# A change to a kernel

A Trainium2 kernel in raw Bass. Each change is traced through the code before it is run; then its result is given, and at the end why.

## The inputs

The reference program's inputs, by name, type and shape:

~~~text
x: float32 [12500, 128]
src: int32 [412500]
dst: int32 [412500]
edge_attr_64: float32 [412500, 64]
L0_gnn_W_in: float32 [128, 128]
L0_gnn_b_in: float32 [128]
L0_gnn_W_out: float32 [128, 128]
L0_gnn_b_out: float32 [128]
L0_gnn_w_ih: float32 [384, 256]
L0_gnn_w_hh: float32 [384, 128]
L0_gnn_b_ih: float32 [384]
L0_gnn_b_hh: float32 [384]
L1_gnn_W1: float32 [320, 128]
L1_gnn_b1: float32 [128]
L1_gnn_W2: float32 [128, 128]
L1_gnn_b2: float32 [128]
L1_gnn_Wa: float32 [64, 1]
L1_gnn_ba: float32 [1]
~~~

## The kernel

This version passes the check below. Parts that the changes do not touch are left out, as marked.

~~~python
import concourse.bass as bass
from concourse import mybir
import numpy as np
F32 = mybir.dt.float32
I32 = mybir.dt.int32
BF16 = mybir.dt.bfloat16
ALU = mybir.AluOpType
ACT = mybir.ActivationFunctionType
AXX = mybir.AxisListType.X
P = 128
N, D, E, BOND = 12500, 128, 412500, 64
NB = -(-N // P)
# ... lines 13 to 16 left out
TP = 125
TT = E // TP
assert TP * TT == E and BK >= NB
RING = 16
HALF = RING // 2
QUAD = 4
# ... lines 23 to 52 left out
PT = 10
PIECES = 3 * D
XW = PIECES // 2
HEAD = 2
# ... lines 57 to 67 left out
XSLOTS = 7
WHOLE = TP // 16 * 16
RINGW = 10528
# ... lines 71 to 76 left out
DEEP = GRPS * HALF
LOOK = 2 * GRPS
# ... lines 79 to 81 left out
        self.engine, self.sem, self.base, self.turn, self.per, self.n = engine, sem, 0, 0, 0, 0
    def loop(self, turn, per):
        self.turn, self.per, self.n = turn, per, 0
# ... lines 85 to 87 left out
        self.turn, self.per, self.n = 0, 0, 0
# ... lines 89 to 105 left out
class Core:
    def __init__(self, nc, ins, out):
        self.nc, self.ins, self.out = nc, ins, out
        def sb(name, shape, dt=F32):
# ... lines 110 to 116 left out
        self.before = sb("before", [P, P], BF16)
        self.after = sb("after", [P, P], BF16)
# ... lines 119 to 132 left out
        self.run = sb("run", [P, 2 * (NB + 1)])
        self.small = sb("small", [P, 512])
# ... lines 135 to 138 left out
        self.ba = sb("ba", [P, 1])
        self.sum_out = self.p3_flat[:, 0:(NB + 1) * (D + 1)].rearrange("p (b d) -> p b d", d=D + 1)
        self.spare = self.p3_flat[:, (NB + 1) * (D + 1):(NB + 1) * XW]
        self.bank = [nc.alloc_psum_tensor(f"bank{n}", [P, 512], F32) for n in range(8)]
        self.iota_p = self.bank[7][:, 0:P]
        def dram(name, shape, dt=F32):
            return nc.dram_tensor(name, shape, dt).ap()
# ... lines 146 to 162 left out
        self.s_w = nc.alloc_semaphore("weights_in")
        self.s_acc0 = nc.alloc_semaphore("sums_zeroed")
    def part(self, first, words):
        return self.ring[:, first:first + words]
    def sem(self, name):
        self.stage_sems.append(self.nc.alloc_semaphore(name))
        return self.stage_sems[-1]
# ... lines 170 to 177 left out
def load_constants_and_count(c):
    nc, ins = c.nc, c.ins
# ... lines 180 to 188 left out
    after = scratch[:, 7000:7000 + TT // 2].bitcast(BF16)
# ... lines 190 to 320 left out
    part = lambda first, words: scratch[:, first:first + words]
# ... lines 322 to 380 left out
def sort_by_dst(c):
    nc = c.nc
    s_step, s_h, s_rank, s_pos = c.sem("sort_steps"), c.sem("sort_hot"), c.sem("sort_ranks"), c.sem("sort_positions")
    s_run, s_go, s_bond = c.sem("sort_run_in"), c.sem("sort_go"), c.sem("sort_bonds_in")
    s_sc, s_bsc = c.sems("sort_scattered", PT), c.sems("sort_bonds_scattered", PT)
    pairs = c.pairs()
    pair = c.small[0:TP, 0:2 * PT].bitcast(I32).rearrange("p (k b) -> p k b", k=PT)
# ... lines 388 to 393 left out
    tmp, junk = c.part(2 * TT + 1000, NB)[0:TP, :], c.part(2 * TT + 1200, NB)[0:TP, :]
    bond = c.part(2 * TT, PT * BOND)[0:TP, :]
    bonds = c.ins["bond"].rearrange("(p t) b -> p (t b)", p=TP)
    run = c.run[0:TP, 0:NB]
# ... lines 398 to 458 left out
def slot_values(c, engine, row, first, n, most=None):
# ... lines 460 to 464 left out
def list_ids_by_slot(c):
# ... lines 466 to 468 left out
    STEPS, W = SG // TRIO, TRIO * P
# ... lines 470 to 548 left out
def sum_in_first(c):
    nc = c.nc
    s_tab, s_ready, s_zero, s_go = c.sem("p_tables"), c.sem("p_iota"), c.sem("p_zeroed"), c.sem("p_go")
    s_ids, s_g = c.sems("p_ids_in", LOOK), c.sems("p_gathered", DEEP)
    s_hot, s_digits, s_agg, s_acc = c.sem("p_hot"), c.sem("p_digit_hot"), c.sem("p_summed"), c.sem("p_added")
    s_digits_read, s_counted, s_cross = c.sem("p_digits_read"), c.sem("p_counted"), c.sem("p_cross_copied")
    s_cnt, s_out = c.sem("p_counts"), c.sem("p_counts_out")
    s_x = c.sem("p_x_in")
    PAIRS, BANKS, W = HALF // 2, 4, D + 1
    TURNS_P = B_GROUP // LOOK
    gath = c.part(0, DEEP * W).rearrange("p (k r) -> p k r", k=DEEP)
    top = DEEP * W
# ... lines 561 to 574 left out
    with nc.Block() as block:
# ... lines 576 to 642 left out
        def _(act):
# ... lines 644 to 654 left out
            act.wait_ge(s_x, 32)
            act.wait_ge(c.s_xpad, 16)
        @block.gpsimd
        def _(pool):
            pool.wait_ge(s_zero, 2)
            with pool.Fori(0, TURNS_P) as i:
                for g in range(LOOK):
                    u = i * LOOK + g
                    pool.wait_ge(s_ids[g], 32 * i + 32)
                    pool.wait_ge(s_agg, u * PAIRS + PAIRS)
                    pool.sem_inc(s_go, 1)
# ... lines 666 to 672 left out
        def _(pe):
            pe.sem_inc(s_digits_read, 2)
            pe.sem_inc(s_agg, GRPS * PAIRS)
            pe.sem_inc(s_acc, 2 * BANKS)
            pe.wait_ge(s_zero, 2)
# ... lines 678 to 691 left out
            with pe.Fori(0, TURNS_P) as i:
                for g in range(LOOK):
                    u = i * LOOK + g
                    count(u, g)
                    pe.wait_ge(s_hot, u + 1)
                    for r in range(PAIRS):
# ... lines 698 to 703 left out
                        last.then_inc(s_agg, 1)
            blank(False).then_inc(s_counted, 1)
            pe.wait_ge(s_cross, 2)
            for s in range(2):
                for t in range(HALF):
                    last = nc.tensor.matmul(counts[:, s * HV:(s + 1) * HV], c.ident[0:HALF * HU, t * HU:(t + 1) * HU],
                                            cross_s[s][:, t * HV:(t + 1) * HV], start=(t == 0), stop=(t == HALF - 1),
                                            skip_group_check=True)
            last.then_inc(s_counted, 1)
def sort_records(c):
    nc = c.nc
    s_tab, s_run, s_first, s_go = c.sem("r_tables"), c.sem("r_run_in"), c.sem("r_first"), c.sem("r_go")
    s_ids, s_bond, s_sc = c.sems("r_ids_in", GRPS), c.sems("r_bonds_in", DEEP), c.sems("r_scattered", DEEP)
    s_hot, s_t, s_tc = c.sem("r_hot"), c.sem("r_turned"), c.sem("r_turned_copied")
    s_rank, s_read, s_x, s_xv, s_pos = (c.sem("r_ranks"), c.sem("r_ranks_read"), c.sem("r_x_done"),
# ... lines 719 to 721 left out
    top = DEEP * REC
# ... lines 723 to 732 left out
    junk = c.part(top, QUAD * BK1).rearrange("p (k b) -> p k b", k=QUAD)
# ... lines 734 to 736 left out
    run = c.run[0:1, :].rearrange("p (s b) -> p s b", s=2)
# ... lines 738 to 740 left out
    with nc.Block() as block:
        @block.sync
        def _(sp):
            for s in range(2):
                sp.dma_start(run[:, s, :], c.run_dram[1 + s:2 + s, 0:BK1]).then_inc(s_run, 16)
# ... lines 746 to 753 left out
            def load_bonds(u, g, turn):
                starts = slot_values(c, mybir.EngineType.SP, D_STARTS, u * HALF, HALF)
                for k, start in zip(range(g * HALF, (g + 1) * HALF), starts):
                    sp.wait_ge(s_sc[k], turn)
                    sp.dma_start(rec[:, k, HEAD:IDS], c.bond_d[bass.ds(start, P), :]).then_inc(s_bond[k], 16)
# ... lines 759 to 781 left out
        def _(dve):
            nc.vector.memset(rec[:, :, REC - 1], 1.0).then_inc(s_first, 1)
            dve.wait_ge(s_first, 1)
            def decode(i, g, ahead=0):
                u = i * GRPS + (GRPS * ahead + g)
                dve.wait_ge(s_ids[g], 16 * i + (16 * ahead + 16))
                dve.wait_ge(s_xv, u * 4)
                nc.vector.tensor_tensor(hot[g % 2], ids[g][:, 0, :].unsqueeze(2).to_broadcast([P, HALF, P]),
                                        c.iota_p.unsqueeze(1).to_broadcast([P, HALF, P]), ALU.is_equal).then_inc(s_hot, 1)
                nc.vector.tensor_tensor(hist[g % 2], ids[g][:, 1, :].bitcast(I32).unsqueeze(2).to_broadcast([P, HALF, BK1]),
                                        c.iota_p[:, 0:BK1].unsqueeze(1).to_broadcast([P, HALF, BK1]),
                                        ALU.is_equal).then_inc(s_hot, 1)
# ... lines 794 to 811 left out
        def _(pe):
            pe.sem_inc(s_xv, 4)
            pe.wait_ge(s_run, 32)
            def count(weights, j, q):
                hot_src = hist[q // 2 % 2][:, QUAD * q % HALF + j, :]
                return nc.tensor.matmul(ranks[:, j, :], weights[:, :], hot_src, start=False, stop=False,
                                        skip_group_check=True)
# ... lines 819 to 823 left out
            def turn_hot(i, q):
                pe.wait_ge(s_hot, i * QUADS + (2 * (q // 2) + 1))
                pe.wait_ge(s_tc, i * QUADS + (q + 1))
                for j in range(QUAD):
                    last = nc.tensor.transpose(turned[q % 2][:, j, :], hot[q // 2 % 2][:, QUAD * q % HALF + j, :], c.ident_b[:, :])
                last.then_inc(s_t, 1)
            def rank(i, q):
                pe.wait_ge(s_hot, i * QUADS + (2 * (q // 2) + 2))
# ... lines 832 to 842 left out
            def find(i, q):
                blocks = slot_values(c, mybir.EngineType.PE, D_BLOCKS, i * DEEP + QUAD * q, QUAD)
                pe.wait_ge(s_tc, i * QUADS + (q + 3))
                pe.wait_ge(s_xv, i * (2 * QUADS) + 2 * (q + 1))
                for j in range(QUAD):
                    x = c.p3_x[:, bass.ds(blocks[j], 1), :].rearrange("p o d -> p (o d)")
                    last = nc.tensor.matmul(found[q % 2][:, j, :], hot_t[q % 2][:, j, :], x, start=True, stop=True,
                                            skip_group_check=True)
                last.then_inc(s_x, 1)
            pe.sem_inc(s_tc, 2)
# ... lines 853 to 863 left out
        def _(act):
            def copy_hot(i, q):
                act.wait_ge(s_t, i * QUADS + (q + 1))
                nc.scalar.copy(hot_t[q % 2], turned[q % 2]).then_inc(s_tc, 1)
            copy_hot(0, 0)
            with act.Fori(0, TURNS_R) as i:
                for q in range(QUADS):
# ... lines 871 to 874 left out
                    act.wait_ge(s_hot, i * QUADS + (2 * (q // 2) + 2))
# ... lines 876 to 878 left out
                    act.wait_ge(s_x, i * QUADS + (q + 1))
                    nc.scalar.copy(rec[:, ks, XS:XS + D], found[q % 2]).then_inc(s_xv, 1)
        @block.gpsimd
        def _(pool):
            pool.wait_ge(s_first, 1)
            for s in range(2):
                with pool.Fori(s * (TURNS_R // 2), (s + 1) * (TURNS_R // 2)) as i:
                    for q in range(QUADS):
                        pool.wait_ge(s_pos, i * QUADS + (q + 1))
                        pool.wait_ge(s_xv, i * (2 * QUADS) + (2 * q + 6))
                        pool.sem_inc(s_go, 1)
# ... lines 890 to 895 left out
def sum_rest(c):
    nc = c.nc
    s_zero, s_step, s_go = c.sem("s_zeroed"), c.sem("s_steps"), c.sem("s_go")
# ... lines 899 to 902 left out
    PAIRS, IN_BANKS, W = HALF // 2, 2, D + 1
    GROUPS = ((0, 3), (3, QPS))
    gath = c.part(0, DEEP * W).rearrange("p (k r) -> p k r", k=DEEP)
    top = DEEP * W
# ... lines 907 to 916 left out
    with nc.Block() as block:
# ... lines 918 to 944 left out
        def _(dve):
            step = Chain(dve, s_step)
            nc.vector.memset(gath[:, :, D:W], 1.0).then_inc(s_zero, 1)
            nc.vector.memset(c.sum_out, 0.0).then_inc(s_zero, 1)
            dve.wait_ge(s_zero, 2)
            def prepare_in(i, g, ahead=0):
                a, b = g % 2 * HALF, (g % 2 + 1) * HALF
                dve.wait_ge(s_ids[g], 16 * i + (16 * ahead + 16))
                nc.vector.tensor_tensor(hot_in[:, a:b, :], ids[g][:, 1, :].unsqueeze(2).to_broadcast([P, HALF, P]),
                                        c.iota_p.unsqueeze(1).to_broadcast([P, HALF, P]), ALU.is_equal).then_inc(s_hot_in, 1)
            def prepare_out(i, g, h, ahead=0):
                a, b = GROUPS[h]
                lo = lo_out[:, a * QW:b * QW]
                dve.wait_ge(s_win[2 * (g % 2) + h], i * (8 * LOOK * (b - a)) + 16 * (b - a) * (LOOK // 2 * ahead + g // 2 + 1))
# ... lines 959 to 965 left out
            def add_in(u, r, blocks):
                dve.wait_ge(s_agg_in, u * PAIRS + (GRPS * PAIRS + r + 1))
                for k in range(2 * r, 2 * r + 2):
                    to = c.acc[:, bass.ds(blocks[k], 1), :].rearrange("p o d -> p (o d)")
                    dve.wait_ge(s_acc_in, u * HALF + (k + 2 * IN_BANKS))
                    nc.vector.tensor_tensor(to, in_bank[r % IN_BANKS][:, k % 2 * W:(k % 2 + 1) * W], to,
                                            ALU.add).then_inc(s_acc_in, 1)
            def add_out(u, j, blocks):
# ... lines 974 to 976 left out
                nc.vector.tensor_tensor(to, out_bank[j], to, ALU.add).then_inc(s_acc_out, 1)
# ... lines 978 to 980 left out
            with dve.Fori(0, QSTEPS // LOOK) as i:
                step.loop(i, LOOK * 2)
                for g in range(LOOK):
                    u, g1, ahead = i * LOOK + g, (g + 1) % LOOK, (g + 1) // LOOK
# ... lines 985 to 1001 left out
        def _(pool):
            pool.wait_ge(s_zero, 2)
            with pool.Fori(0, QSTEPS // LOOK) as i:
                for g in range(LOOK):
                    pool.wait_ge(s_ids[g], 16 * i + 16)
                    pool.wait_ge(s_agg_in, i * (LOOK * PAIRS) + PAIRS * (g + 1))
                    pool.sem_inc(s_go, 1)
# ... lines 1009 to 1015 left out
        def _(pe):
# ... lines 1017 to 1020 left out
            pe.wait_ge(s_zero, 2)
# ... lines 1022 to 1052 left out
def node_update(c):
    nc, ins = c.nc, c.ins
    s_go, s_tab, s_cnt, s_list, s_made, s_put = (c.sem("go3"), c.sem("n_tables"), c.sem("n_counts_in"), c.sem("n_list_steps"),
                                                 c.sem("n_tables_made"), c.sem("n_tables_out"))
    s_in, s_step, s_t, s_tc = c.sems("n_in", XSLOTS), c.sem("n_steps"), c.sem("n_transposed"), c.sem("n_copied")
    s_zero, s_col, s_fold, s_folded = c.sem("n_zeroed"), c.sem("n_bias_in"), c.sem("n_folds"), c.sem("n_folds_copied")
    s_bias, s_biases, s_rc, s_mean = c.sem("n_bias_pieces"), c.sems("n_bias_rows", 3), c.sem("n_counts"), c.sem("n_means")
    s_gate, s_sig, s_pre, s_tanh = c.sem("n_gates"), c.sem("n_sig"), c.sem("n_pre"), c.sem("n_tanh")
# ... lines 1061 to 1064 left out
    W = D + 1
    top = [0]
    def place(words, part=P, dt=F32):
# ... lines 1068 to 1077 left out
    bias, rest = place(4 * D, 3), place(4 * D, 3)
# ... lines 1079 to 1110 left out
    row = lambda n, width=D: c.rows[0:1, n * D:n * D + width]
    flat = lambda ap: ap.rearrange("p o d -> p (o d)")
    TURN, TURNS_N = 2 * XSLOTS, NB // (2 * XSLOTS)
    with nc.Block() as block:
        @block.sync
        def _(sp):
            sp.wait_ge(s_zero, 4)
            with nc.allow_non_contiguous_dma(reason="one value per partition"):
                sp.dma_start(col_in[:, 0:1], ins["b_in"]).then_inc(s_col, 16)
                sp.dma_start(col_out[:, 1:2], ins["b_out"]).then_inc(s_col, 16)
# ... lines 1121 to 1165 left out
        def _(dve):
            step = Chain(dve, s_step)
            nc.vector.memset(col_in, 0.0).then_inc(s_zero, 1)
            nc.vector.memset(col_out, 0.0).then_inc(s_zero, 1)
            nc.vector.memset(third, 0.0).then_inc(s_zero, 1)
            dve.wait_ge(s_zero, 3)
            nc.vector.memset(third[:, 2:3], 1.0).then_inc(s_zero, 1)
            nc.vector.memset(has, 1.0).then_inc(s_zero, 1)
            step.mark(nc.vector.tensor_scalar(rc_in, c.acc[:, :, D], 1.0, None, ALU.max))
            step.mark(nc.vector.tensor_scalar(rc_out, c.sum_out[:, :, D], 1.0, None, ALU.max))
            dve.wait_ge(s_zero, 5)
# ... lines 1177 to 1183 left out
            nc.vector.tensor_copy(c.weight(W_IH1, 3 * D), c.bank[0][:, 0:3 * D]).then_inc(s_folded, 1)
            nc.vector.tensor_copy(c.weight(W_IH2, 3 * D), c.bank[1][:, 0:3 * D]).then_inc(s_folded, 1)
            step.mark(nc.vector.tensor_copy(bias[:, 0:3 * D], c.bank[2][0:3, 0:3 * D]))
            step.link(nc.vector.tensor_copy(bias[:, 3 * D:4 * D], c.bank[3][0:3, 0:D]))
            nc.vector.tensor_copy(piece[0], bias).then_inc(s_bias, 1)
            nc.vector.tensor_copy(b1_piece[0], row(B_1)).then_inc(s_bias, 1)
            dve.wait_ge(s_bias, 2)
            step.mark(nc.vector.tensor_tensor(rest, bias, piece[0], ALU.subtract))
# ... lines 1192 to 1198 left out
            def gru(i, j):
# ... lines 1200 to 1202 left out
                step.link(nc.vector.tensor_tensor(t1, cand[n][:, 0:D], rz[n][:, 0:D], ALU.mult))
                nc.vector.tensor_tensor(t2, gates[n][:, 2 * D:3 * D], t1, ALU.add).then_inc(s_pre, 1)
                step.mark(nc.vector.scalar_tensor_tensor(keep, rz[n][:, D:2 * D], 1.0, x, ALU.add, ALU.mult))
                dve.wait_ge(s_tanh, b + 1)
                step.link(nc.vector.scalar_tensor_tensor(drop, rz[n][:, D:2 * D], 1.0, t3, ALU.subtract, ALU.mult))
                nc.vector.tensor_tensor(y, keep, drop, ALU.subtract).then_inc(s_y, 1)
                dve.wait_ge(s_y, b + 1)
                dve.sem_inc(s_go, 1)
                step.link(nc.vector.bn_stats(st, y))
                dve.sem_inc(s_go, 1)
# ... lines 1213 to 1224 left out
            nc.vector.tensor_scalar(rstd, mv[:, :, 1], 1e-5, None, ALU.add).then_inc(s_var, 1)
            dve.wait_ge(s_std, 1)
            step.link(nc.vector.reciprocal(rstd, rstd))
            def normalise(g):
# ... lines 1229 to 1232 left out
                for k, b in enumerate(blocks(g)):
                    nc.vector.tensor_scalar(h1[n][:, k * D:(k + 1) * D], nodes[:, b, :], mv[:, b, 0:1],
                                            rstd[:, b:b + 1], ALU.subtract, ALU.mult).then_inc(s_h, 1)
            listing = Chain(dve, s_list)
            def size_buckets():
# ... lines 1238 to 1241 left out
                listing.link(nc.vector.tensor_scalar(tiles, cnt, float(P - 1), None, ALU.add))
                listing.link(nc.vector.tensor_scalar(tiles, tiles, 7, None, ALU.logical_shift_right))
                listing.link(nc.vector.tensor_copy(tiles_f, tiles))
            def end_buckets():
                listing.mark(nc.vector.tensor_tensor_scan(ends, tiles_f, none, 0.0, ALU.add, ALU.add))
                listing.link(nc.vector.scalar_tensor_tensor(skip, tiles_f, -float(P), cnt, ALU.mult, ALU.add))
                listing.link(nc.vector.tensor_scalar(skip[:, BK - 1:BK], a_rows, -1.0, float(SIDE_ROWS), ALU.mult, ALU.add))
            def look_up(n):
# ... lines 1250 to 1256 left out
                listing.link(nc.vector.tensor_tensor(part, part, over(skip), ALU.mult))
                listing.link(nc.vector.reduce_sum(shift[:, a:b], part, AXX))
            def list_slots():
                listing.mark(nc.vector.scalar_tensor_tensor(first_row, c.slotno, float(P), shift, ALU.mult, ALU.add))
                listing.link(nc.vector.tensor_scalar(far, past, float(BK), -float(BK), ALU.is_ge, ALU.mult))
                listing.mark(nc.vector.tensor_tensor(past, past, far, ALU.add))
                listing.link(nc.vector.tensor_scalar(shift, first_row, -float(SIDE_ROWS), None, ALU.add))
                listing.link(nc.vector.tensor_scalar(far, shift, 0.0, float(1 << 20), ALU.is_lt, ALU.mult))
                listing.link(nc.vector.tensor_tensor(far, far, shift, ALU.add))
# ... lines 1266 to 1268 left out
                nc.vector.tensor_scalar(made[3], past, float(NB), float(P), ALU.min, ALU.mult).then_inc(s_made, 1)
# ... lines 1270 to 1280 left out
        def _(pe):
            pe.wait_ge(c.s_w, 15 * 16)
            pe.wait_ge(s_zero, 4)
            pe.wait_ge(s_col, 32)
            nc.tensor.matmul(c.bank[0][:, 0:3 * D], c.weight(W_IN), c.weight(W_IH1, 3 * D), start=True, stop=True)
            nc.tensor.matmul(c.bank[1][:, 0:3 * D], c.weight(W_OUT), c.weight(W_IH2, 3 * D), start=True, stop=True)
            nc.tensor.matmul(c.bank[2][:, 0:3 * D], col_in, c.weight(W_IH1, 3 * D), start=True, stop=False,
                             skip_group_check=True)
            nc.tensor.matmul(c.bank[2][:, 0:3 * D], col_out, c.weight(W_IH2, 3 * D), start=False, stop=False,
                             skip_group_check=True)
            nc.tensor.matmul(c.bank[2][:, 0:2 * D], third, row(B_HH, 2 * D), start=False, stop=False,
                             skip_group_check=True)
            nc.tensor.matmul(c.bank[2][:, 0:3 * D], third, row(B_IH, 3 * D), start=False, stop=True,
                             skip_group_check=True)
            nc.tensor.matmul(c.bank[3][:, 0:D], third, row(B_HH + 2), start=True, stop=True).then_inc(s_fold, 1)
            def transposes(i, j):
# ... lines 1297 to 1299 left out
                pe.wait_ge(s_tc, 2 * b + 2)
# ... lines 1301 to 1303 left out
                nc.tensor.matmul(turned[n][0:9, 3 * P:4 * P], has[:, bass.ds(b, 1), :, :].rearrange("p o c k -> p (o c k)"),
                                 c.ident_b[:, :], start=True, stop=True).then_inc(s_t, 1)
            pe.sem_inc(s_tc, 4)
            pe.sem_inc(s_pre, 2)
# ... lines 1308 to 1313 left out
            def gate(i, j):
                n, b = j % 2, i * TURN + j
                pe.wait_ge(s_pre, b + 1)
                pe.wait_ge(s_tc, 2 * b + 6)
                in_t, out_t, x_t = (m_t[n][:, k * P:(k + 1) * P] for k in range(3))
                nc.tensor.matmul(gates[n][:, 0:3 * D], in_t, c.weight(W_IH1, 3 * D), start=True, stop=False,
                                 skip_group_check=True)
                nc.tensor.matmul(gates[n][:, 0:3 * D], out_t, c.weight(W_IH2, 3 * D), start=False, stop=False,
                                 skip_group_check=True)
                nc.tensor.matmul(gates[n][:, 0:2 * D], x_t, c.weight(W_HH, 2 * D), start=False, stop=False,
                                 skip_group_check=True)
                nc.tensor.matmul(gates[n][:, 0:3 * D], has_t[n], rows9[:, 0:3 * D], start=False, stop=True,
                                 skip_group_check=True)
# ... lines 1327 to 1344 left out
            def products(g):
# ... lines 1346 to 1349 left out
                to_p, to_q = c.bank[2 + g % 2], c.bank[4 + g % 2]
                nc.tensor.matmul(by_block(to_p, g), c.ones[0:3, :], b1_rows.unsqueeze(1).to_broadcast([3, len(blocks(g)), D]),
                                 start=True, stop=False, skip_group_check=True)
                for k in range(len(blocks(g))):
                    cols = slice(k * D, (k + 1) * D)
                    nc.tensor.matmul(to_p[:, cols], hT[g % 2][:, cols], c.weight(W_1A), start=False,
                                     stop=(k == len(blocks(g)) - 1), skip_group_check=True)
                    last = nc.tensor.matmul(to_q[:, cols], hT[g % 2][:, cols], c.weight(W_1B), start=True, stop=True,
                                            skip_group_check=True)
# ... lines 1359 to 1365 left out
        def _(act):
            def scale(b, n):
                act.wait_ge(s_t, b + 1)
                for to, sums, rc in ((m_in[n], c.acc, rc_in), (m_out[n], c.sum_out, rc_out)):
                    nc.scalar.activation(to, flat(sums[:, bass.ds(b, 1), 0:D]), ACT.Copy,
                                         scale=rc[:, bass.ds(b, 1)]).then_inc(s_mean, 1)
            def copy(b, n):
                act.wait_ge(s_t, b + 3)
                act.wait_ge(s_gate, b + 1)
                nc.scalar.copy(m_t[n], turned[n][:, 0:3 * P]).then_inc(s_tc, 1)
                nc.scalar.copy(has_t[n], turned[n][0:9, 3 * P:4 * P]).then_inc(s_tc, 1)
            act.sem_inc(s_t, 2)
# ... lines 1378 to 1382 left out
            def gate(i, j, ahead):
                n, b = j % 2, i * TURN + j
                if ahead > 0:
                    copy(b + 1, 1 - n)
                if ahead > 1:
                    scale(b + 2, n)
                act.wait_ge(s_gate, b + 3)
                nc.scalar.activation(rz[n], gates[n][:, 0:2 * D], ACT.Sigmoid).then_inc(s_sig, 1)
                act.wait_ge(s_pre, b + 3)
# ... lines 1392 to 1404 left out
            def take_products(g):
                act.wait_ge(s_pq, g + 1)
                nc.scalar.copy(those(c.p3_x, g), by_block(c.bank[2 + g % 2], g)).then_inc(s_high, 1)
                if g >= 2:
                    act.wait_ge(s_qout[g % 2], 16 * (g // 2))
                nc.scalar.copy(q[g % 2][:, 0:size(g)], c.bank[4 + g % 2][:, 0:size(g)]).then_inc(s_q, 1)
            copy_h(0)
            for g in range(G):
                if g + 1 < G:
                    copy_h(g + 1)
                take_products(g)
def messages(c):
    nc, ins = c.nc, c.ins
    OCTS, PAIR, BANKS_M = 4, 2 * BOND, ((0, 3), (3, 6), (6, HALF))
    s_zero, s_wide, s_ld, s_g = c.sem("m_zeroed"), c.sem("m_wide_in"), c.sems("m_loaded", OCTS), c.sems("m_gathered", OCTS)
    s_idx, s_lo, s_hot, s_t, s_tc = (c.sem("m_index"), c.sem("m_local"), c.sem("m_onehot"), c.sem("m_transposed"),
# ... lines 1421 to 1427 stand in the diff
    beyond = c.p3_flat[:, (NB + 1) * D:(NB + 1) * XW]
    gath = [beyond[:, g * HALF * D:(g + 1) * HALF * D].rearrange("p (k d) -> p k d", d=D) for g in range(OCTS)]
    top = OCTS * HALF * D
    msg = [beyond[:, top + n * HALF * (D + 1):top + (n + 1) * HALF * (D + 1)].rearrange("p (k d) -> p k d", d=D + 1)
           for n in range(2)]
    assert top + 2 * HALF * (D + 1) <= (NB + 1) * (XW - D)
    edge = [c.part(g * HALF * EW, HALF * EW).rearrange("p (k r) -> p k r", r=2 * EW) for g in range(OCTS)]
    top = OCTS * HALF * EW
    onehot = [c.part(top + g * HALF * P, HALF * P).rearrange("p (k d) -> p k d", d=P) for g in range(OCTS)]
    top += OCTS * HALF * P
    hot_t = [c.part(top + n * HALF * P, HALF * P).rearrange("p (k d) -> p k d", d=P) for n in range(2)]
    top += 2 * HALF * P
# ... lines 1440 to 1462 stand in the diff
                    first_w = k % 2 * HEAD
                    sp.dma_start(to[:, k // 2, k % 2 * EW:(k % 2 + 1) * EW],
                                 c.edges[row // B_STARTS][bass.ds(starts[k], P), first_w:first_w + EW]).then_inc(sem, 16)
            with sp.Fori(0, B_FIRST) as i:
                for g in range(OCTS):
                    sp.wait_ge(s_t, i * OCTS + (g + T_0 - OCTS + 1))
                    load(edge[g], A_STARTS, i * OCTS + g, s_ld[g])
            sp.sem_inc(s_both, 1)
            with sp.Fori(0, A_LAST - B_FIRST) as j:
                for g in range(OCTS):
                    m = j * OCTS + (B_FIRST * OCTS + g)
                    sp.wait_ge(s_t, m + (T_0 - OCTS + 1))
                    load(edge[g], A_STARTS, m, s_ld[g])
                    sp.wait_ge(s_both, j * OCTS + (g + 1))
                    load(other, B_STARTS, m, s_alt)
            with sp.Fori(A_LAST, TURNS_M + 1) as i:
                for g in range(OCTS):
                    sp.wait_ge(s_t, i * OCTS + (g + T_0 - OCTS + 1))
                    load(edge[g], B_STARTS, i * OCTS + g, s_ld[g])
            for g in range(OCTS):
                sp.wait_ge(s_ld[g], ALL * (TURNS_M + 1))
            sp.wait_ge(s_alt, ALL * OCTS * (A_LAST - B_FIRST))
        @block.vector
        def _(dve):
# ... lines 1487 to 1494 stand in the diff
            def add_other(j, g):
                dve.wait_ge(s_alt, j * (ALL * OCTS) + ALL * (g + 1))
                nc.vector.tensor_tensor(edge[g], edge[g], other, ALU.add).then_inc(s_both, 1)
                dve.wait_ge(s_both, j * OCTS + (g + 2))
            def find(i, g, ahead=0, shared=None):
                dve.wait_ge(s_ld[g], ALL * i + ALL * (ahead + 1))
                if shared is not None:
                    add_other(shared, g)
                nc.vector.tensor_scalar(gidx[g].rearrange("p (k h) -> p k h", h=2), ids_of(g, 1), float(N - 1), None,
                                        ALU.min).then_inc(s_idx, 1)
                local = lo[g].rearrange("p (k h) -> p k h", h=2)
# ... lines 1506 to 1511 stand in the diff
                                        iota_w.unsqueeze(1).to_broadcast([P, HALF, P]), ALU.is_equal).then_inc(s_hot, 1)
            def add_gathered(i, g, ahead=0):
                for q in range(2):
                    dve.wait_ge(s_x, i * (2 * OCTS) + (X_0 + 2 * (ahead * OCTS + g) + q + 1))
                    dve.wait_ge(s_g[g], ALL * i + ALL * (ahead + 1))
                    rows = gath[g][:, QUAD * q:QUAD * (q + 1), :]
                    nc.vector.tensor_tensor(rows, x_bank[q][:, :].rearrange("p (k d) -> p k d", d=D), rows,
                                            ALU.add).then_inc(s_pre, 1)
            def add_sums(i, g):
                blocks = slot_values(c, mybir.EngineType.DVE, S_BLOCKS, i * (OCTS * HALF) + g * HALF, HALF)
                for r, (a, b) in enumerate(BANKS_M):
                    dve.wait_ge(s_agg, i * (3 * OCTS) + (AGG_0 + 3 * g + r + 1))
                    for k in range(a, b):
                        dst = c.acc[:, bass.ds(blocks[k], 1), :].rearrange("p o d -> p (o d)")
                        dve.wait_ge(s_acc, i * (OCTS * HALF) + (ACC_0 + g * HALF + k))
                        nc.vector.tensor_tensor(dst, sums[r][:, (k - a) * (D + 1):(k - a + 1) * (D + 1)], dst,
                                                ALU.add).then_inc(s_acc, 1)
# ... lines 1529 to 1546 stand in the diff
                body(j + (B_FIRST - 1), j)
            with dve.Fori(A_LAST - 1, TURNS_M) as i:
                body(i)
            dve.wait_ge(s_acc, ACC_0 + S_SLOTS)
        @block.gpsimd
        def _(pool):
            def gather(i, g):
                pool.wait_ge(s_idx, i * OCTS + (g + 1))
                pool.wait_ge(s_msg, i * (OCTS * HALF) + (MSG_0 - OCTS * HALF + HALF * (g + 1)))
                pool.sem_inc(s_go, 1)
                for k in range(HALF):
                    pool.indirect_dma_start(
                        out=gath[g][:, k, :], out_offset=None, in_=c.q_dram,
                        in_offset=bass.IndirectOffsetOnAxis(ap=gidx[g][:, k:k + 1], axis=0),
                    ).then_inc(s_g[g], 16)
            with pool.Fori(0, TURNS_M) as i:
                for g in range(OCTS):
                    gather(i, g)
# ... lines 1565 to 1575 stand in the diff
                pe.wait_ge(s_tc, i * (2 * OCTS) + (TC_0 + 2 * m))
                pe.wait_ge(s_ld[g], ALL * i + ALL * (ahead + 1))
                for k in range(HALF):
                    hot = onehot[g][:, k, :].bitcast(BF16).rearrange("p (d h) -> p d h", h=2)[:, :, 1]
                    nc.tensor.transpose(t_bank[:, k, :], hot, c.ident_b[:, :])
                for k in range(HALF // 2):
                    last = nc.tensor.transpose(b_bank[:, k, :], edge[g][:, k, HEAD:HEAD + 2 * BOND], c.ident)
                last.then_inc(s_t, 1)
            def products(i, g, ahead=0):
                m, n = ahead * OCTS + g, g % 2
                pe.wait_ge(s_tc, i * (2 * OCTS) + (TC_0 + 2 * m + 2))
                for q in range(2):
                    blocks = slot_values(c, mybir.EngineType.PE, S_BLOCKS, i * (OCTS * HALF) + (m * HALF + QUAD * q), QUAD)
                    pe.wait_ge(s_pre, i * (2 * OCTS) + (PRE_0 + 2 * m - 1 + q))
                    for r in range(2):
                        pair = 2 * q + r
                        nc.tensor.matmul(x_bank[q][:, r * 2 * D:(r + 1) * 2 * D], bond_t[n][:, pair, :], wide,
                                         start=True, stop=False, skip_group_check=True)
                        for j in range(2 * r, 2 * r + 2):
                            p = c.p3_x[:, bass.ds(blocks[j], 1), :].rearrange("p o d -> p (o d)")
# ... lines 1596 to 1607 stand in the diff
                    pe.wait_ge(s_msg, i * (OCTS * HALF) + (MSG_0 + g * HALF + b))
                    for k in range(a, b):
                        last = nc.tensor.matmul(sums[r][:, (k - a) * (D + 1):(k - a + 1) * (D + 1)], onehot[g][:, k, :],
                                                msg[g % 2][:, k, :], start=True, stop=True, skip_group_check=True)
                    last.then_inc(s_agg, 1)
            transposes(0, 0)
            transposes(0, 1)
            products(0, 0)
            with pe.Fori(0, TURNS_M) as i:
                for g in range(OCTS):
                    products(i, (g + 1) % OCTS, (g + 1) // OCTS)
                    transposes(i, (g + 2) % OCTS, (g + 2) // OCTS)
                    sum_up(i, g)
        @block.scalar
        def _(act):
            def copies(i, g, ahead=0):
# ... lines 1624 to 1639 stand in the diff
                        nc.scalar.activation(msg[n][:, k, 0:D], gath[g][:, k, :], ACT.Relu,
                                             scale=msg[n][:, k, D:D + 1]).then_inc(s_msg, 1)
            copies(0, 0)
            copies(0, 1)
            with act.Fori(0, TURNS_M) as i:
# ... lines 1645 to 1653 stand in the diff
    GROUPS_F = -(-NB // FOUR)
    CHUNKS = GROUPS_F // CHUNK
    assert CHUNKS * CHUNK == GROUPS_F
    HB = 14
    s_h, s_t, s_tc, s_m = c.sems("f_h_in", NB // HB), c.sem("f_turned"), c.sem("f_turned_copied"), c.sem("f_products")
    s_a, s_y, s_st, s_ag = c.sem("f_added"), c.sem("f_y"), c.sem("f_stats"), c.sem("f_moments")
    s_var, s_std, s_rec, s_nm = c.sem("f_var"), c.sem("f_std"), c.sem("f_rstd"), c.sem("f_shift")
    s_o, s_out = c.sem("f_norm"), c.sem("f_out")
    y = c.p3_flat[:, 0:NB * D].rearrange("p (b d) -> p b d", d=D)
    sums_t = [c.part(n * FOUR * P, FOUR * P) for n in range(2)]
    top = 2 * FOUR * P
    stats = [c.part(top + n * 32, 6 * FOUR).rearrange("p (j k) -> p j k", k=6) for n in range(2)]
    top += 64
    mv = c.part(top, 2 * NB).rearrange("p (b k) -> p b k", k=2)
    rstd, shift = c.part(top + 2 * NB, NB), c.part(top + 3 * NB, NB)
    turned, product = c.bank[0:2], c.bank[2:6]
# ... lines 1670 to 1672 left out
    with nc.Block() as block:
# ... lines 1674 to 1687 left out
        def _(pe):
            def transposes(g):
                if g >= 2:
                    pe.wait_ge(s_tc, g - 1)
                for j, b in enumerate(blocks(g)):
                    last = nc.tensor.transpose(turned[g % 2][:, j * P:(j + 1) * P], c.acc[:, b, 0:D], c.ident)
                last.then_inc(s_t, 1)
            for g in range(2):
                transposes(g)
            for g in range(GROUPS_F):
                pe.wait_ge(s_tc, g + 1)
                if g >= 4:
                    pe.wait_ge(s_a, g - 3)
                for j, b in enumerate(blocks(g)):
                    last = nc.tensor.matmul(product[g % 4][:, j * D:(j + 1) * D], sums_t[g % 2][:, j * P:(j + 1) * P],
                                            c.weight(W_2), start=True, stop=True, skip_group_check=True)
# ... lines 1704 to 1707 left out
        def _(act):
            def normalise(g):
                k = g // CHUNK
                act.wait_ge(s_nm, k + 1)
                for b in blocks(g):
                    nc.scalar.activation(y[:, b, :], y[:, b, :], ACT.Identity, scale=rstd[:, b:b + 1],
                                         bias=shift[:, b:b + 1]).then_inc(s_o, 1)
# ... lines 1715 to 1718 left out
            for g in range(GROUPS_F):
                act.wait_ge(s_t, g + 1)
# ... lines 1721 to 1723 left out
                nc.scalar.copy(sums_t[g % 2][:, 0:n], turned[g % 2][:, 0:n]).then_inc(s_tc, 1)
# ... lines 1725 to 1738 left out
        def _(dve):
            def add_h(g):
# ... lines 1741 to 1744 left out
                nc.vector.scalar_tensor_tensor(
                    y[:, b.start:b.stop, :], y[:, b.start:b.stop, :], 2.0,
                    product[g % 4][:, 0:len(b) * D].rearrange("p (b d) -> p b d", d=D), ALU.mult, ALU.add).then_inc(s_a, 1)
            def add_b2(g):
                dve.wait_ge(s_a, g + 1)
                for b in blocks(g):
                    nc.vector.scalar_tensor_tensor(y[:, b, :], c.b2[:, :], c.acc[:, b, D:D + 1], y[:, b, :],
                                                   ALU.mult, ALU.add).then_inc(s_y, 1)
# ... lines 1753 to 1758 left out
            def moments(g):
# ... lines 1760 to 1762 left out
                if g % CHUNK == CHUNK - 1:
                    k = g // CHUNK
                    dve.wait_ge(s_ag, upto(g))
                    nc.vector.tensor_scalar(rstd[:, chunk(k)], mv[:, chunk(k), 1], 1e-5, None, ALU.add).then_inc(s_var, 1)
            def invert(k):
# ... lines 1768 to 1770 left out
                nc.vector.scalar_tensor_tensor(shift[:, chunk(k)], mv[:, chunk(k), 0], -1.0, rstd[:, chunk(k)],
                                               ALU.mult, ALU.mult).then_inc(s_nm, 1)
# ... lines 1773 to 1785 left out
def build(nc, ins, out):
    c = Core(nc, ins, out)
# ... lines 1788 to 1794 left out
def kernel(x, src, dst, edge_attr_64, L0_gnn_W_in, L0_gnn_b_in, L0_gnn_W_out, L0_gnn_b_out, L0_gnn_w_ih,
# ... lines 1796 to 1805 left out
    arrays = {
# ... lines 1807 to 1809 left out
        "Wa": a(L1_gnn_Wa), "b_in": a(L0_gnn_b_in)[:, None], "b_out": a(L0_gnn_b_out)[:, None],
        "b_ih": a(L0_gnn_b_ih)[None], "b_hh": a(L0_gnn_b_hh)[None], "b1": a(L1_gnn_b1)[None],
        "b2": a(L1_gnn_b2)[None], "ba": a(L1_gnn_ba)[None],
    }
    nc = _bacc.Bacc("TRN2", target_bir_lowering=False, num_devices=1)
    given, ins = {}, {}
    for name, array in arrays.items():
        given[f"in_{name}"] = np.ascontiguousarray(array)
        ins[name] = nc.dram_tensor(f"in_{name}", array.shape, mybir.dt.from_np(array.dtype), kind="ExternalInput").ap()
    out = nc.dram_tensor("out_0", (N, D), F32, kind="ExternalOutput").ap()
    build(nc, ins, out)
    return _run(nc, [given], core_ids=[0]).results[0]["out_0"]
~~~

## The check

Each version is built for the chip and then run in the instruction-level simulator with its race detector on. The run must end, and the outputs must be finite and agree with the reference within bounds. A version can fail by a data race, a semaphore race, a deadlock, NaN or inf, wrong values, a read of memory that it has not written, or a refusal by the build. The simulator fills memory that was never written with NaN and refuses most reads of bytes that still belong to an earlier tile.

## Change 1, to the kernel above

~~~diff
--- before.py
+++ after.py
@@ -1421,7 +1421,7 @@
                                      c.sem("m_t_copied"))
     s_x, s_pre, s_w, s_msg, s_agg, s_acc = (c.sem("m_pre_done"), c.sem("m_pre_added"), c.sem("m_weights"), c.sem("m_msg"),
                                             c.sem("m_sum_done"), c.sem("m_added"))
-    s_go, s_wx, s_alt, s_both = c.sem("m_go"), c.sem("m_weights_done"), c.sem("m_other_loaded"), c.sem("m_other_added")
+    s_go, s_logit, s_alt, s_both = c.sem("m_go"), c.sem("m_logits"), c.sem("m_other_loaded"), c.sem("m_other_added")
     EW, TURNS_M = HEAD + BOND, S_BODIES
     assert OCTS * HALF == BODY
     ALL = 16 * HALF
@@ -1440,23 +1440,24 @@
     bond_t = [c.part(top + n * HALF // 2 * P, HALF // 2 * P).rearrange("p (k d) -> p k d", d=P) for n in range(2)]
     top += HALF * P
     wide = c.part(top, 2 * D)
-    wide_a = c.part(top + 2 * D, 2)
-    other = c.part(top + 2 * D + 2, HALF * EW).rearrange("p (k r) -> p k r", r=2 * EW)
-    assert top + 2 * D + 2 + HALF * EW <= RINGW
+    other = c.part(top + 2 * D, HALF * EW).rearrange("p (k r) -> p k r", r=2 * EW)
+    assert top + 2 * D + HALF * EW <= RINGW
     lo = [c.small[:, 8 * g:8 * g + 8] for g in range(OCTS)]
+    logit = [c.small[:, 128 + 8 * g:136 + 8 * g] for g in range(OCTS)]
+    junk = [c.small[:, 192 + n * BOND:192 + (n + 1) * BOND] for n in range(5)] + [c.run[:, n * BOND:(n + 1) * BOND] for n in range(3)]
+    wa_row = gath[0][:, 0, 0:BOND]
     gidx = [c.small[:, 64 + 8 * g:72 + 8 * g].bitcast(I32) for g in range(OCTS)]
     t_bank = c.bank[0][:, :].bitcast(BF16).rearrange("p (k d) -> p k d", d=P)
     b_bank = c.bank[1][:, :].rearrange("p (k d) -> p k d", d=P)
-    x_bank, w_bank, sums, iota_w = c.bank[2:4], c.bank[4][:, 0:HALF], c.bank[5:8], c.bank[4][:, P:2 * P]
-    X_0, T_0, TC_0, PRE_0, W_0, MSG_0, AGG_0, ACC_0 = 4, OCTS, 2, 2, 1, OCTS * HALF, 6, HALF
+    x_bank, wa, sums, iota_w = c.bank[2:4], c.bank[4][:, 0:BOND], c.bank[5:8], c.bank[4][:, P:2 * P]
+    X_0, T_0, TC_0, PRE_0, MSG_0, AGG_0, ACC_0 = 4, OCTS, 2, 2, OCTS * HALF, 6, HALF
     with nc.Block() as block:
         @block.sync
         def _(sp):
-            sp.wait_ge(s_zero, 5)
+            sp.wait_ge(s_zero, 4)
             for n in range(2):
                 sp.dma_start(wide[n * BOND:(n + 1) * BOND, n * D:(n + 1) * D], ins["W1c"]).then_inc(s_wide, 16)
-                with nc.allow_non_contiguous_dma(reason="one value per partition"):
-                    sp.dma_start(wide_a[n * BOND:(n + 1) * BOND, n:n + 1], ins["Wa"]).then_inc(s_wide, 16)
+            sp.dma_start(wa_row, ins["Wa"].rearrange("b o -> o b").to_broadcast([P, BOND])).then_inc(s_wide, 16)
             def load(to, row, m, sem):
                 starts = slot_values(c, mybir.EngineType.SP, row, m * HALF, HALF, most=SIDE_ROWS)
                 for k in range(HALF):
@@ -1487,8 +1488,10 @@
             nc.vector.memset(c.acc[:, :, :], 0.0).then_inc(s_zero, 1)
             nc.vector.memset(c.p3_x[:, NB, :], 0.0).then_inc(s_zero, 1)
             nc.vector.memset(wide, 0.0).then_inc(s_zero, 1)
-            nc.vector.memset(wide_a, 0.0).then_inc(s_zero, 1)
             nc.vector.tensor_copy(iota_w, c.iota).then_inc(s_zero, 1)
+            dve.wait_ge(s_zero, 4)
+            dve.wait_ge(s_wide, 48)
+            nc.vector.tensor_copy(wa, wa_row).then_inc(s_zero, 1)
             dve.wait_ge(s_zero, 5)
             def ids_of(g, n):
                 return edge[g][:, :, n:2 * EW:2 * EW - HEAD]
@@ -1506,6 +1509,14 @@
                 block = c.blk_s[:, bass.ds(i * (OCTS * HALF) + (ahead * OCTS + g) * HALF, HALF)]
                 nc.vector.tensor_tensor(local, ids_of(g, 0), block.rearrange("p (k h) -> p k h", h=2),
                                         ALU.subtract).then_inc(s_lo, 1)
+            def weigh(i, g, ahead=0):
+                if ahead or g:
+                    dve.wait_ge(s_logit, i * OCTS + (ahead * OCTS + g))
+                for k in range(HALF):
+                    first = HEAD + k % 2 * BOND
+                    last = nc.vector.tensor_tensor_reduce(junk[k], wa, edge[g][:, k // 2, first:first + BOND], 1.0, 0.0, ALU.mult,
+                                                          ALU.add, logit[g][:, k:k + 1])
+                last.then_inc(s_logit, 1)
             def mark_src(i, g, ahead=0):
                 dve.wait_ge(s_lo, i * OCTS + (ahead * OCTS + g + 1))
                 nc.vector.tensor_tensor(onehot[g], lo[g].unsqueeze(2).to_broadcast([P, HALF, P]),
@@ -1529,18 +1540,20 @@
             for g in range(3):
                 find(0, g)
             for g in range(2):
+                weigh(0, g)
                 mark_src(0, g)
             add_gathered(0, 0)
-            dve.wait_ge(s_w, W_0 + 1)
+            weigh(0, 2)
             mark_src(0, 2)
             find(0, 3)
+            weigh(0, 3)
             def body(i, shared=None):
                 for g in range(OCTS):
                     add_gathered(i, (g + 1) % OCTS, (g + 1) // OCTS)
-                    dve.wait_ge(s_w, i * OCTS + (W_0 + g + 2))
                     mark_src(i, (g + 3) % OCTS, (g + 3) // OCTS)
                     find(i, g, 1, shared)
                     add_sums(i, g)
+                    weigh(i, g, 1)
             with dve.Fori(0, B_FIRST - 1) as i:
                 body(i)
             with dve.Fori(0, A_LAST - B_FIRST) as j:
@@ -1565,11 +1578,11 @@
             gather(TURNS_M, 0)
         @block.tensor
         def _(pe):
-            for sem, first in ((s_x, X_0), (s_t, T_0), (s_tc, TC_0), (s_pre, PRE_0), (s_w, W_0), (s_msg, MSG_0),
+            for sem, first in ((s_x, X_0), (s_t, T_0), (s_tc, TC_0), (s_pre, PRE_0), (s_msg, MSG_0),
                                (s_agg, AGG_0), (s_acc, ACC_0)):
                 pe.sem_inc(sem, first)
             pe.wait_ge(s_zero, 5)
-            pe.wait_ge(s_wide, 64)
+            pe.wait_ge(s_wide, 48)
             def transposes(i, g, ahead=0):
                 m = ahead * OCTS + g
                 pe.wait_ge(s_hot, i * OCTS + (m + 1))
@@ -1596,12 +1609,6 @@
                             last = nc.tensor.matmul(x_bank[q][:, j * D:(j + 1) * D], hot_t[n][:, QUAD * q + j, :], p,
                                                     start=False, stop=True, skip_group_check=True)
                     last.then_inc(s_x, 1)
-                pe.wait_ge(s_w, i * OCTS + (W_0 + m))
-                pe.wait_ge(s_hot, i * OCTS + (m + 2))
-                for pair in range(HALF // 2):
-                    last = nc.tensor.matmul(w_bank[:, 2 * pair:2 * pair + 2], bond_t[n][:, pair, :], wide_a, start=True,
-                                            stop=True, skip_group_check=True)
-                last.then_inc(s_wx, 1)
             def sum_up(i, g):
                 for r, (a, b) in enumerate(BANKS_M):
                     pe.wait_ge(s_acc, i * (OCTS * HALF) + (ACC_0 - HALF + g * HALF + b))
@@ -1624,16 +1631,14 @@
                 m, n = ahead * OCTS + g, g % 2
                 act.wait_ge(s_t, i * OCTS + (T_0 + m + 1))
                 act.wait_ge(s_x, i * (2 * OCTS) + (X_0 - 2 + 2 * m))
-                if m >= 2:
-                    act.wait_ge(s_wx, i * OCTS + (m - 1))
                 nc.scalar.copy(hot_t[n], t_bank).then_inc(s_tc, 1)
                 nc.scalar.copy(bond_t[n], b_bank).then_inc(s_tc, 1)
             def message(i, g):
                 n = g % 2
                 act.wait_ge(s_agg, i * (3 * OCTS) + (AGG_0 - 3 + 3 * g))
-                act.wait_ge(s_wx, i * OCTS + (g + 1))
-                nc.scalar.activation(msg[n][:, :, D], w_bank, ACT.Sigmoid, bias=c.ba[:, :]).then_inc(s_w, 1)
-                act.wait_ge(s_w, i * OCTS + (W_0 + g + 1))
+                act.wait_ge(s_logit, i * OCTS + (g + 1))
+                nc.scalar.activation(msg[n][:, :, D], logit[g], ACT.Sigmoid, bias=c.ba[:, :]).then_inc(s_w, 1)
+                act.wait_ge(s_w, i * OCTS + (g + 1))
                 for q in range(2):
                     act.wait_ge(s_pre, i * (2 * OCTS) + (PRE_0 + 2 * g + q + 1))
                     for k in range(QUAD * q, QUAD * (q + 1)):
@@ -1645,9 +1650,6 @@
                 for g in range(OCTS):
                     message(i, g)
                     copies(i, (g + 2) % OCTS, (g + 2) // OCTS)
-            act.wait_ge(s_agg, AGG_0 + 3 * OCTS * TURNS_M - 3)
-            act.wait_ge(s_wx, TURNS_M * OCTS + 1)
-            nc.scalar.activation(msg[0][:, :, D], w_bank, ACT.Sigmoid, bias=c.ba[:, :]).then_inc(s_w, 1)
 def finish(c):
     nc = c.nc
     FOUR, CHUNK = 4, 5
~~~

### Trace

1. The hunks in order.
 - Names: `s_wx` becomes `s_logit`.
 - Layout: `wide_a` goes, `other` moves down two words; `logit`, `junk` (in `c.small` and `c.run`) and `wa_row` (in `gath[0]`) are new; bank 4 columns 0:64 become `wa`; `W_0` goes.
 - SP: waits for `s_zero` 4 and issues one broadcast load of `Wa`.
 - DVE set-up: copies `wa_row` to `wa`.
 - `weigh`: eight `tensor_tensor_reduce` per group.
 - DVE schedule: the `s_w` waits go and `weigh` calls appear.
 - PE: no `s_w` preset, `s_wide` 48, the weight matmuls and their waits go.
 - ACT: the `s_wx` waits go, the sigmoid reads `logit[g]`, the tail goes.

2. Space. `edge` ends at 4·8·66 = 2112, `onehot` at 6208, `hot_t` at 8256, `bond_t` at 9280, `wide` at 9536 and `other` at 9536 + 528 = 10064, within `RINGW` = 10528. In `c.small`, `lo` holds 0:32, `gidx` 64:96, `logit` 128:160, and five `junk` rows 192:512, which ends exactly at 512. Three more rows take `c.run` 0:192, and `c.run` has 2·99 = 198 words. Nothing printed in this stage uses those bytes otherwise.

3. Does the start-up sequence count right? DVE increments `s_zero` after `acc`, `p3_x`, `wide` and `iota_w`, which makes 4. SP waits for 4, then issues two `W1c` loads and `wa_row`, 3·16 = 48. DVE waits for `s_zero` 4 and `s_wide` 48, copies `wa`, and reaches 5; PE waits for 5 and 48. SP needs nothing that follows the DVE's wait, so there is no cycle. Each wait takes the full sum, so the shared `s_wide` is unambiguous.

4. `wa_row` lies in `gath[0]`, which the gathers also write. Could `gather(0, 0)` land before the copy has read it? Its `s_msg` wait is for 32 − 32 + 8 = 8, satisfied by the preset of 32. Its `s_idx` wait is for 1, from `find(0, 0)`, which DVE issues after `dve.wait_ge(s_zero, 5)`. That wait includes the copy. The two uses are ordered.

5. Operands of `tensor_tensor_reduce`: `wa` is [128, 64] in PSUM, the bond slice [128, 64] in SBUF, the result in SBUF. The Trainium skill's PSUM page allows a VectorE instruction one tensor input from PSUM, and there is one. All start at partition 0. The argument order (output, two inputs, scale, start value, two ops, accumulator) is consistent; the Trainium skill does not say how the builder names them.

6. Are the columns right? For even k SP loads `first_w` = 0, so head occupies 0:2 and bond 2:66. For odd k, `first_w` = 2 places bond at 66:130 and ids at 130:132. `first = HEAD + k % 2 * BOND` gives 2 or 66, both matching. The logit order by k matches `msg[n][:, :, D]`, [128, 8] on both sides.

7. Bank 4 formerly had PE writing, ACT reading and DVE reading. Now `wa` and `iota_w` are both written and read by DVE alone. The removed `s_w` and `s_hot` waits that held the three apart have no conflict left in this bank.

8. Did those removed waits also protect something else? `mark_src` of m overwrites `onehot` of m − 4; `add_sums` of m − 4 came earlier and waited for all three `s_agg` counts, after PE's transposes and sums. For `bond_t[n]` in `copies`, ACT's wait 4 − 2 + 2m equals `s_x` after `products(m − 2)`, 4 + 2(m − 1). The remaining matmul readers of `bond_t` are inside that count. Both buffers remain protected.

9. `edge[g]` gains a reader. SP reloads it after the transpose of the previous turn's m. That transpose waits for `s_hot` m + 1 from `mark_src(m)`. Order on DVE: before the loop `weigh(0,0)`, `mark_src(0,0)`, `weigh(0,1)`, `mark_src(0,1)`, `weigh(0,2)`, `mark_src(0,2)`, `weigh(0,3)`. In body i, step g marks 4i+g+3 and ends with weighing 4i+4+g, so step g+1 marks what step g weighed. For i = 5, g = 0: mark 23, weigh 24; then g = 1 marks 24. The weighing is always in front, and the skill's PSUM page makes the VectorE queue strict FIFO. FIFO issue alone does not state completion. However, each instruction's pipeline drains before the next starts, per the Vector page's account of DRAIN, so the reads are over when the later mark completes.

10. First availability: `find` of the same m waits for `s_ld[g]` and always precedes `weigh`. In the shared section `add_other` waits for its own `s_both`, so the sum is visible before weighing.

11. `logit[g]` as ACT input: `message(i, g)` waits for 4i+g+1, reached by the last reduce of weigh m = 4i+g. Overwriting by `weigh(i, g, 1)` follows `add_sums(i, g)`, which waits for `s_agg`; PE's sums waited for `s_msg`, and those activations followed `s_w` m + 1, after the sigmoid read. `junk` and earlier columns: weigh m waits for `s_logit` = m, every former one, so reused rows are ordered. `s_w` now starts at 0, and the wait m + 1 fits without `W_0`.

12. Cycle check on the first trip. `message(0,0)` needs `weigh(0,0)`, already issued; `add_gathered(0,0)` needs `products(0,0)`; `products(0,1)` needs `s_pre` 3 from it; `transposes(0,2)` needs `mark_src(0,2)`. `weigh` waits only on DVE's own earlier increments. Nothing loops back.

13. The tail. The last `weigh` is behind the last `add_sums`, and ACT now ends on `copies(TURNS_M, 1)`; no printed wait covers either. Could `finish` collide? It uses `c.part` words up to 1024 + 64 + 4·98 = 1480, while `edge[3]` is 1584:2112 and `hot_t[1]` and `bond_t[1]` lie far above. No memory overlap follows. How the block's end treats the late increments is not shown in the printed code. PE's final `products` are ahead of `sum_up`, which DVE awaits.

14. The counts, orders and operands examined all close. The riskiest new access is `weigh` reading `edge[g]` against SP's reload, closed by `weigh` standing before `mark_src` and by `pe.wait_ge(s_hot, i * OCTS + (m + 1))`. The remaining doubts are the unawaited tail and the reduce instruction's acceptance by the build. A pass is forecast.

Verdict before the run: it passes the check (chance of passing: 80 in 100).

### Result

The version passed the check.

## Why change 1 passed

A near version failed with a data race:

~~~text
RaceCondition: Single-core race (core 0)
WRITE(small) without proper synchronization with prior op WRITE(small) which is DVE instruction #16000, but this WRITE is only synchronized with DVE instructions through #15993.
Prior Instruction I-15763 : DVE TENSOR_TENSOR_REDUCE out=[dt.float32@small_set+192:[[512, 128], [1, 64]], dt.float32@small_set+128:[[512, 128], [1, 1]]] in=[dt.float32@bank4_set:[[512, 128], [1, 64]], dt.float32@ring_set+2:[[10528, 128], [1, 64]], 0, 1] isa_opcode=174 verify=True op_name=TENSOR_TENSOR_REDUCE rd1_en=True subdim=0 shape=CustomDveShape.TTSS imm2=0.0 row=1 perf_max=0 stateful=False 
[cut]
~~~

From that version to this one:

~~~diff
--- before.py
+++ after.py
@@ -1445,5 +1445,6 @@
     lo = [c.small[:, 8 * g:8 * g + 8] for g in range(OCTS)]
     logit = [c.small[:, 128 + 8 * g:136 + 8 * g] for g in range(OCTS)]
-    junk, wa_row = c.small[:, 192:192 + BOND], c.small[:, 320:320 + BOND]
+    junk = [c.small[:, 192 + n * BOND:192 + (n + 1) * BOND] for n in range(5)] + [c.run[:, n * BOND:(n + 1) * BOND] for n in range(3)]
+    wa_row = gath[0][:, 0, 0:BOND]
     gidx = [c.small[:, 64 + 8 * g:72 + 8 * g].bitcast(I32) for g in range(OCTS)]
     t_bank = c.bank[0][:, :].bitcast(BF16).rearrange("p (k d) -> p k d", d=P)
@@ -1510,7 +1511,9 @@
                                         ALU.subtract).then_inc(s_lo, 1)
             def weigh(i, g, ahead=0):
+                if ahead or g:
+                    dve.wait_ge(s_logit, i * OCTS + (ahead * OCTS + g))
                 for k in range(HALF):
                     first = HEAD + k % 2 * BOND
-                    last = nc.vector.tensor_tensor_reduce(junk, wa, edge[g][:, k // 2, first:first + BOND], 1.0, 0.0, ALU.mult,
+                    last = nc.vector.tensor_tensor_reduce(junk[k], wa, edge[g][:, k // 2, first:first + BOND], 1.0, 0.0, ALU.mult,
                                                           ALU.add, logit[g][:, k:k + 1])
                 last.then_inc(s_logit, 1)
~~~

The riskiest place is the scratch output of the new reduces, which nothing reads. In the near version all eight reduces of a `weigh` call, and every later call, wrote one row, `junk = c.small[:, 192:192 + BOND]`. The message's prior write is `small_set+192` with `small_set+128` and `ring_set+2`: the k = 0 reduce on `edge[0]`, DVE instruction #16000. The later write was synchronized only through #15993. It is not named; likely it is the k = 1 reduce of the same call.

Three edits differ. `junk[k]` gives each k its own row: five at `c.small` 192:512 and three at `c.run` 0:192, so no two reduces of one call share a row. `dve.wait_ge(s_logit, i * OCTS + (ahead * OCTS + g))` orders reuse between calls: call m waits for m increments, and the last reduce of each call gives one. The first call needs no wait. `wa_row` moved to `gath[0]` because `small` 320:384 became a row; step 4's chain orders the first gather after its copy.

The deciding rule comes from the message: program order on DVE does not synchronize two writes of the same bytes. The Vector page says DRAIN makes no same-engine read-after-write safe; it does not speak of two writes. What the near version would do on a chip is not run.

The trace in hindsight. Step 11 decided it: "weigh m waits for `s_logit` = m" orders the reused rows, and step 2 counts the eight separate rows. Step 14 ranked `edge[g]` as riskiest; the near run points to `junk`. Step 9 is false in "each instruction's pipeline drains before the next starts": the Vector page says a next op that is not held starts earlier, and that DRAIN is no data-visibility fence. What orders the reload is the in-order queue with `s_hot` and `s_t`. The other recounted numbers hold: 10064, 48, 8 and 1480. Step 13 is false in "No memory overlap follows": it checked `c.part` alone, while the last `weigh` reads `wa` in bank 4, the last `copies` reads banks 0 and 1, and `finish` writes those banks as `product` and `turned`, so that order too rests on the block's end. Step 13 left the block's end open, and step 5 left the argument order to a guess. The pass settles both for the simulator.

To carry over. When a change adds several VectorE instructions with a throwaway output, check that each writes separate bytes or that a wait that covers the earlier writer (here on the increment of the call's last reduce) or an explicit drain stands before reuse, even though nothing reads the result.
